# Attention turn: the segmented running-max scan is widened to two steps per edge, with its maxima buffers and step count laid out again to match

A Trainium2 kernel in raw Bass, reviewed for correctness before it was run.

## The reference

~~~python
import numpy as np
import jax
import jax.numpy as jnp
def _softmax(x, axis=-1):
    return jax.nn.softmax(x, axis=axis)
def _gelu(x):
    return jax.nn.gelu(x, approximate=True)
def _silu(x):
    return jax.nn.silu(x)
def _sigmoid(x):
    return jax.nn.sigmoid(x)
def _layernorm(x, axis=-1, eps=1e-05):
    m = jnp.mean(x, axis=axis, keepdims=True)
    v = jnp.var(x, axis=axis, keepdims=True)
    return (x - m) / jnp.sqrt(v + eps)
def _scatter_add(tgt, idx, src, axis=0):
    return tgt.at[idx].add(src)
def _segment_sum(src, seg, n):
    return jax.ops.segment_sum(src, seg, n)
kernel_name = 'mk_gnn_preln_d2_gnn_r16_6fbc54'
def setup_inputs(seed: int=0):
    np.random.seed(seed)
    _w = jnp.asarray
    def _rec_inputs():
        import jax
        import jax.numpy as jnp
        _gk = jax.random.key(seed)
        x = -0.000202 + 1 * jax.random.normal(jax.random.fold_in(_gk, 1), (6250, 64), jnp.float32)
        src = jax.random.randint(jax.random.fold_in(_gk, 2), (200000,), 0, 6250, jnp.int32)
        dst = jax.random.randint(jax.random.fold_in(_gk, 3), (200000,), 0, 6250, jnp.int32)
        _o = jnp.argsort(dst, stable=True)
        src = src[_o]
        dst = dst[_o]
        edge_attr_16 = 0.000312547 + 1.00004 * jax.random.normal(jax.random.fold_in(_gk, 11), (200000, 16), jnp.float32)
        return (x, src, dst, edge_attr_16)
    x, src, dst, edge_attr_16 = _rec_inputs()
    def _L0_gnn_setup():
        import jax, jax.numpy as jnp
        import numpy as np
        N = 6250
        E = 62500
        C = 64
        H = 4
        O = C // H
        NEG_SLOPE = 0.2
        def _gatv2_layer(x, src, dst, Wl, Wr, a, b):
            xl = (x @ Wl).reshape(N, H, O)
            xr = (x @ Wr).reshape(N, H, O)
            s = jax.nn.leaky_relu(xl[src] + xr[dst], NEG_SLOPE)
            e = jnp.einsum('eho,ho->eh', s, a)
            m = jax.ops.segment_max(e, dst, num_segments=N)
            ex = jnp.exp(e - m[dst])
            denom = jax.ops.segment_sum(ex, dst, num_segments=N)
            alpha = ex / (denom[dst] + 1e-16)
            out = jax.ops.segment_sum(xl[src] * alpha[:, :, None], dst, num_segments=N)
            return out.reshape(N, H * O) + b
        key = jax.random.key(seed)
        ks = jax.random.split(key, 14)
        x = jax.random.normal(ks[0], (N, C), dtype=jnp.float32)
        edge_index = jax.random.randint(ks[1], (2, E), 0, N, dtype=jnp.int64)
        s = 1.0 / np.sqrt(C)
        params = {}
        for l in range(3):
            params[f'Wl{l + 1}'] = jax.random.normal(ks[2 + 4 * l], (C, H * O), dtype=jnp.float32) * s
            params[f'Wr{l + 1}'] = jax.random.normal(ks[3 + 4 * l], (C, H * O), dtype=jnp.float32) * s
            params[f'a{l + 1}'] = jax.random.normal(ks[4 + 4 * l], (H, O), dtype=jnp.float32) * s
            params[f'b{l + 1}'] = jnp.zeros((H * O,), dtype=jnp.float32)
        return {'x': x, 'edge_index': edge_index, **params}
    _L0_gnn_all = _L0_gnn_setup()
    _L0_gnn_in = {k: v for k, v in _L0_gnn_all.items() if k in ('Wl1', 'Wr1', 'a1', 'b1', 'Wl2', 'Wr2', 'a2', 'b2', 'Wl3', 'Wr3', 'a3', 'b3')}
    del _L0_gnn_all
    def _L1_gnn_setup():
        import jax, jax.numpy as jnp
        import numpy as np
        N_NODES = 3125
        N_EDGES = 62500
        IN_SIZE = 64
        OUT_SIZE = 64
        EDGE_DIM = 16
        BN_EPS = 1e-05
        GIN_EPS = 0.0
        key = jax.random.key(seed)
        ks = jax.random.split(key, 10)
        s = 1.0 / np.sqrt(IN_SIZE)
        return {'x': jax.random.normal(ks[0], (N_NODES, IN_SIZE), dtype=jnp.float32), 'edge_index': jax.random.randint(ks[1], (2, N_EDGES), 0, N_NODES, dtype=jnp.int64), 'edge_attr': jax.random.normal(ks[2], (N_EDGES, EDGE_DIM), dtype=jnp.float32), 'W_edge': jax.random.uniform(ks[3], (IN_SIZE, EDGE_DIM), jnp.float32, -s, s), 'b_edge': jnp.zeros((IN_SIZE,), jnp.float32), 'W1': jax.random.uniform(ks[4], (OUT_SIZE, IN_SIZE), jnp.float32, -s, s), 'b1': jnp.zeros((OUT_SIZE,), jnp.float32), 'gamma': jnp.ones((OUT_SIZE,), jnp.float32), 'beta': jnp.zeros((OUT_SIZE,), jnp.float32), 'W2': jax.random.uniform(ks[5], (OUT_SIZE, OUT_SIZE), jnp.float32, -1.0 / np.sqrt(OUT_SIZE), 1.0 / np.sqrt(OUT_SIZE)), 'b2': jnp.zeros((OUT_SIZE,), jnp.float32)}
    _L1_gnn_all = _L1_gnn_setup()
    _L1_gnn_in = {k: v for k, v in _L1_gnn_all.items() if k in ('W_edge', 'b_edge', 'W1', 'b1', 'gamma', 'beta', 'W2', 'b2')}
    del _L1_gnn_all
    return {'x': x, 'src': src, 'dst': dst, 'edge_attr_16': edge_attr_16, 'L0_gnn_Wl1': _L0_gnn_in['Wl1'], 'L0_gnn_Wr1': _L0_gnn_in['Wr1'], 'L0_gnn_a1': _L0_gnn_in['a1'], 'L0_gnn_b1': _L0_gnn_in['b1'], 'L0_gnn_Wl2': _L0_gnn_in['Wl2'], 'L0_gnn_Wr2': _L0_gnn_in['Wr2'], 'L0_gnn_a2': _L0_gnn_in['a2'], 'L0_gnn_b2': _L0_gnn_in['b2'], 'L0_gnn_Wl3': _L0_gnn_in['Wl3'], 'L0_gnn_Wr3': _L0_gnn_in['Wr3'], 'L0_gnn_a3': _L0_gnn_in['a3'], 'L0_gnn_b3': _L0_gnn_in['b3'], 'L1_gnn_W_edge': _L1_gnn_in['W_edge'], 'L1_gnn_b_edge': _L1_gnn_in['b_edge'], 'L1_gnn_W1': _L1_gnn_in['W1'], 'L1_gnn_b1': _L1_gnn_in['b1'], 'L1_gnn_gamma': _L1_gnn_in['gamma'], 'L1_gnn_beta': _L1_gnn_in['beta'], 'L1_gnn_W2': _L1_gnn_in['W2'], 'L1_gnn_b2': _L1_gnn_in['b2']}
def reference(x, src, dst, edge_attr_16, L0_gnn_Wl1, L0_gnn_Wr1, L0_gnn_a1, L0_gnn_b1, L0_gnn_Wl2, L0_gnn_Wr2, L0_gnn_a2, L0_gnn_b2, L0_gnn_Wl3, L0_gnn_Wr3, L0_gnn_a3, L0_gnn_b3, L1_gnn_W_edge, L1_gnn_b_edge, L1_gnn_W1, L1_gnn_b1, L1_gnn_gamma, L1_gnn_beta, L1_gnn_W2, L1_gnn_b2):
    import jax
    import jax.numpy as jnp
    def _L0_gnn_ref(x, edge_index, Wl1, Wr1, a1, b1, Wl2, Wr2, a2, b2, Wl3, Wr3, a3, b3):
        import jax, jax.numpy as jnp
        import numpy as np
        N = 6250
        E = 62500
        C = 64
        H = 4
        O = C // H
        NEG_SLOPE = 0.2
        def _gatv2_layer(x, src, dst, Wl, Wr, a, b):
            xl = (x @ Wl).reshape(N, H, O)
            xr = (x @ Wr).reshape(N, H, O)
            s = jax.nn.leaky_relu(xl[src] + xr[dst], NEG_SLOPE)
            e = jnp.einsum('eho,ho->eh', s, a)
            m = jax.ops.segment_max(e, dst, num_segments=N)
            ex = jnp.exp(e - m[dst])
            denom = jax.ops.segment_sum(ex, dst, num_segments=N)
            alpha = ex / (denom[dst] + 1e-16)
            out = jax.ops.segment_sum(xl[src] * alpha[:, :, None], dst, num_segments=N)
            return out.reshape(N, H * O) + b
        src, dst = (edge_index[0], edge_index[1])
        h = jax.nn.relu(_gatv2_layer(x, src, dst, Wl1, Wr1, a1, b1))
        h = jax.nn.relu(_gatv2_layer(h, src, dst, Wl2, Wr2, a2, b2))
        h = _gatv2_layer(h, src, dst, Wl3, Wr3, a3, b3)
        return h
    def _L1_gnn_ref(x, edge_index, edge_attr, W_edge, b_edge, W1, b1, gamma, beta, W2, b2):
        import jax, jax.numpy as jnp
        import numpy as np
        N_NODES = 3125
        N_EDGES = 62500
        IN_SIZE = 64
        OUT_SIZE = 64
        EDGE_DIM = 16
        BN_EPS = 1e-05
        GIN_EPS = 0.0
        src = edge_index[0]
        dst = edge_index[1]
        ea = edge_attr @ W_edge.T + b_edge
        msg = jax.nn.relu(x[src] + ea)
        agg = jax.ops.segment_sum(msg, dst, num_segments=x.shape[0])
        h = (1.0 + GIN_EPS) * x + agg
        h = h @ W1.T + b1
        mean = jnp.mean(h, axis=0)
        var = jnp.var(h, axis=0)
        h = gamma * (h - mean) * jax.lax.rsqrt(var + BN_EPS) + beta
        h = jax.nn.relu(h)
        return h @ W2.T + b2
    edge_index = jnp.stack([src, dst])
    h = jnp.maximum(_layernorm(x, axis=-1), 0.0)
    x = x + _L0_gnn_ref(h, edge_index, L0_gnn_Wl1, L0_gnn_Wr1, L0_gnn_a1, L0_gnn_b1, L0_gnn_Wl2, L0_gnn_Wr2, L0_gnn_a2, L0_gnn_b2, L0_gnn_Wl3, L0_gnn_Wr3, L0_gnn_a3, L0_gnn_b3)
    h = jnp.maximum(_layernorm(x, axis=-1), 0.0)
    x = x + _L1_gnn_ref(h, edge_index, edge_attr_16, L1_gnn_W_edge, L1_gnn_b_edge, L1_gnn_W1, L1_gnn_b1, L1_gnn_gamma, L1_gnn_beta, L1_gnn_W2, L1_gnn_b2)
    return x
_drawn_inputs = setup_inputs
def setup_inputs(seed=0):
    import zlib
    import numpy as np
    out = dict(_drawn_inputs(seed))
    spreads = {'L0_gnn_b1': (0.0, 0.1),
     'L0_gnn_b2': (0.0, 0.1),
     'L0_gnn_b3': (0.0, 0.1),
     'L1_gnn_b_edge': (0.0, 0.1),
     'L1_gnn_b1': (0.0, 2.0),
     'L1_gnn_gamma': (1.0, 0.2),
     'L1_gnn_beta': (0.0, 0.1),
     'L1_gnn_b2': (0.0, 0.1)}
    factors = {'L0_gnn_Wr1': 200.0,
     'L0_gnn_a1': 2.777,
     'L0_gnn_Wr2': 200.0,
     'L0_gnn_a2': 64.0,
     'L0_gnn_Wr3': 200.0,
     'L0_gnn_a3': 200.0}
    for name, (base, spread) in spreads.items():
        noise = np.random.default_rng([zlib.crc32(name.encode()), seed]).standard_normal(out[name].shape)
        drawn = base * np.exp(spread * noise) if base else spread * noise
        out[name] = jnp.asarray(drawn.astype(out[name].dtype))
    for name, factor in factors.items():
        out[name] = (out[name] * factor).astype(out[name].dtype)
    return out
~~~

## The kernel before

This version passed the check below.

Parts that the change does not touch are left out, as marked.

~~~python
from contextlib import ExitStack
import numpy as np
import concourse.bass as bass
from concourse import mybir
ALU = mybir.AluOpType
ACT = mybir.ActivationFunctionType
AX = mybir.AxisListType
F32 = mybir.dt.float32
BF16 = mybir.dt.bfloat16
F32R = mybir.dt.float32r
I16 = mybir.dt.int16
I32 = mybir.dt.int32
P = 128
N, C, H, O = 6250, 64, 4, 16
E, KE = 200000, 16
LAYERS = 3
G = 16
J = 1568
TURNS = J // G
PAIRS = TURNS // 2
FETCHED = (4, 5)
PAIR = sum(FETCHED)
STEPS = TURNS + 2
STEP_PAIRS = PAIRS + 1
MOST = max(FETCHED)
SHARES = tuple(((0, n - 2), (n - 2, n)) for n in FETCHED)
SHARE_BANK = (0, MOST - 2)
GD = tuple(G - n for n in FETCHED)
AHEAD_AT = tuple(GD[0] - PAIR + k * FETCHED[0] for k in range(2))
EP = P * J
B = 49
NB = P * B
GB = 7
GROUPS = B // GB
EC = tuple(n * P for n in FETCHED)
HOT = tuple(GB * n for n in EC)
ECX, HOTX = max(EC), max(HOT)
PARTS = 2
BUILD_FIRST = 3
ROUND = 1.5 * 2.0 ** 23
G1 = G + 1
HO = O + 1
FO = 5
SUMS = (0, FO * 4, 36, 52, 68)
LIN_SUMS = (0, 22, 43, 64)
V = H * HO
TW = C + H
WW = TW + C
ROW = V + H
SR = 196
SROWS = EP // SR
ZERO_ROW = EP
NEG = -1.0e38
EPS = 1e-5
SLOPE = 0.2
LAST_PAD = N - (P - 1) * B
HALF_GB = GB // 2
COLS_G = (HALF_GB + 1) * P
LAST_GROUPS, LAST_REST = LAST_PAD // GB, LAST_PAD % GB
assert LAST_REST == 2 * HALF_GB
def build(nc, t):
    with ExitStack() as ctx:
        def sb(name, shape, dt=F32):
            return ctx.enter_context(nc.sbuf_tensor("sb_" + name, shape, dt))
        def sem(name):
            return ctx.enter_context(nc.semaphore(name))
        def two(name):
            return [sem(f"{name}{k}") for k in range(2)]
        xl_table = nc.dram_tensor("xl_table", (NB, TW), F32, kind="Internal").ap()
        xr_table = nc.dram_tensor("xr_table", (NB, C), F32, kind="Internal").ap()
        marks = nc.dram_tensor("marks", (EP + NB, C), F32, kind="Internal").ap()
        state_rows = nc.dram_tensor("state_rows", (EP + 1, ROW), F32, kind="Internal").ap()
        agg_rows = nc.dram_tensor("agg_rows", (EP + 1, C), F32, kind="Internal").ap()
        splitters = nc.dram_tensor("splitters", (SROWS,), I32, kind="Internal").ap()
        codes = nc.dram_tensor("codes", (STEPS, HOTX), I16, kind="Internal").ap()
        hots = nc.dram_tensor("hots", (STEPS, P, HOTX), BF16, kind="Internal").ap()
# ... lines 77 to 81 left out
        XR = sb("XR", [P, B, C])
# ... lines 83 to 89 left out
        with ExitStack() as early:
            hot_f = [early.enter_context(nc.sbuf_tensor(f"sb_hot_f{k}", [P, max(HOT[k], B * ROW)], F32)) for k in range(2)]
            wide = early.enter_context(nc.sbuf_tensor("sb_wide", [P, 2 * NB + 256], F32))
# ... lines 93 to 98 left out
        XL = hot_f[1][:, 0:B * TW].rearrange("p (b r) -> p b r", b=B)
# ... lines 100 to 149 left out
        ra = sb("ra", [P, 2, P])
        local = sb("local", [P, ROW])
        lane_no = sb("lane_no", [P, P])
        fix_part = sb("fix_part", [P, P])
        fix_block = sb("fix_block", [P, B])
        fix_mask = sb("fix_mask", [P, B])
        mm = sb("mm", [P, HO, H])
        mw = sb("mw", [P, 2, V])
        carry_in = sb("carry_in", [P, 2, V])
        idx = sb("idx", [P, 2, G], I32)
        xl = sb("xl", [P, 2, G, TW])
        mark = sb("mark", [P, 2, G, C])
        same_c = sb("same_c", [P, C, G])
        split_all = mark[:, 0].rearrange("p g c -> p (g c)").bitcast(I32)
        split_hit = mark[:, 1].rearrange("p g c -> p (g c)")
        xr_carry = sb("xr_carry", [P, C])
        neg_h = sb("neg_h", [P, H, G1])
        s = sb("s", [P, G, C])
        lr = sb("lr", [P, G, C])
        e_in = sb("e_in", [P, 2, H, G1])
        m_run = sb("m_run", [P, 2, H, G1])
        wf_arg = sb("wf_arg", [P, 2, H, G])
        v_in = sb("v_in", [P, V, G1])
        v_g = sb("v_g", [P, G, C])
        s_run = sb("s_run", [P, V, G1])
        turn_out = sb("turn_out", [P, 2, G, ROW])
        pe_src = s[0:STEPS].rearrange("p g c -> p (g c)")[:, 0:ECX].bitcast(I32)
        pe_tmp = lr[0:STEPS].rearrange("p g c -> p (g c)")[:, 0:ECX]
        out_flat = turn_out[:].rearrange("p k g r -> p (k g r)")
        src_r = out_flat[:, 0:3 * STEP_PAIRS * PAIR].rearrange("p (a n) -> p a n", a=3)
        pe_codes = [xl[0:STEPS, 1].rearrange("p g c -> p (g c)")[:, 0:3 * ECX // 2].bitcast(I16),
                    v_g[0:STEPS].rearrange("p g c -> p (g c)")[:, 0:3 * ECX // 2].bitcast(I16),
                    out_flat[0:STEPS, 3 * STEP_PAIRS * PAIR:3 * STEP_PAIRS * PAIR + ECX // 2].bitcast(I16)]
# ... lines 183 to 193 left out
        pG = ctx.enter_context(nc.psum_tensor("pG", [P, MOST, 512], F32))
        pT, pP = pG[:, 0:2, :], pG[:, 2:4, :]
        pB = ctx.enter_context(nc.psum_tensor("pB", [P, 1536], F32))
# ... lines 197 to 270 left out
        s_u, s_uc, s_sq, s_bnstd, s_bnp, s_y = (sem(n) for n in (
            "u_product", "u_copied", "u_squared", "bn_std_ready", "bn_params", "y_ready"))
        s_mean, s_total, s_fold = sem("mean_ready"), sem("totals_ready"), sem("halves_folded")
        s_o, s_final, s_result = sem("o_product"), sem("final_ready"), sem("result_out")
        def chain(eng, signal, base=0):
            count = [0]
            def done(ins):
                count[0] += 1
                ins.then_inc(signal, 1)
            def last():
                eng.wait_ge(signal, base + count[0])
            return done, last, count
        K_TURN, K_ENDS, K_NODE = 5, 10, 4 * GROUPS
        LAYER_ROWS = tuple(16 * (PAIRS * GD[k] - (PAIR, 0)[k]) for k in range(2))
        def rows_of(l, before, k):
            return l * LAYER_ROWS[k] + before * (16 * GD[k]) + 16 * (AHEAD_AT[0], GD[1])[k]
        block = ctx.enter_context(nc.Block())
        @block.sync
        def _(sp):
            sp.dma_start(dst_i, t["dst_edges"]).then_inc(s_dst, 16)
            sp.dma_start(dst_before_i, t["dst_before"]).then_inc(s_dst, 16)
            sp.dma_start(run_next[:, :], t["dst_next_run"]).then_inc(s_dst, 16)
            sp.dma_start(x[:].rearrange("p b c -> p (b c)"), t["x_nodes"].rearrange("(p b) c -> p (b c)", p=P)).then_inc(s_x, 16)
            sp.dma_start(ident[:, :], t["identity"]).then_inc(s_const, 16)
            sp.dma_start(node_no[:, :], t["node_no"]).then_inc(s_const, 16)
# ... lines 296 to 305 left out
            with sp.Fori(0, J * C // (B * C)) as i:
                sp.dma_start(marks_runs[:, bass.ds(i * (B * C), B * C)], zeros[:, 0:B * C]).then_inc(s_filled, 16)
            sp.dma_start(b_all[:, :], t["b_rows"].partition_broadcast(P)).then_inc(s_late, 16)
            for half in range(2):
# ... lines 310 to 331 left out
            def load_mark(turn, k):
                sp.dma_start(mark[:, k].rearrange("p g c -> p (g c)"),
                             marks_runs[:, bass.ds(turn * (G * C), G * C)]).then_inc(s_mark[k], 16)
            def load_attr(turn, k):
                sp.dma_start(attr[:, k, :], t["attr_t"][bass.ds(turn, 1)].rearrange("a p q -> (a p) q")).then_inc(s_attr[k], 16)
            def next_idx(l, before, turn, k):
                sp.wait_ge(s_xl[k], rows_of(l, before, k))
                sp.sem_inc(s_passed, 1)
                load_idx(turn, k)
            def load_idx(turn, k):
                sp.dma_start(idx[:, k, :], t["src_edges"][:, bass.ds(turn * G, G)]).then_inc(s_idx[k], 16)
            def load_hot(step, k):
                sp.dma_start(staged[k].rearrange("p m e -> p (m e)"),
                             hots[bass.ds(step, 1)].rearrange("a p e -> (a p) e")[:, 0:HOT[k]]).then_inc(s_hot_in[k], 16)
            def store_turn(turn_all, turn, k):
                sp.wait_ge(s_out, turn_all + 1)
                sp.sem_inc(s_passed, 1)
                sp.dma_start(state_runs[:, bass.ds(turn * (G * ROW), G * ROW)],
                             turn_out[:, k].rearrange("p g r -> p (g r)")).then_inc(s_stored[k], 16)
            def last_rows_copied(l):
                sp.wait_ge(s_last_out, l + 1)
# ... lines 353 to 364 left out
            def store_hot(step, k):
                sp.dma_start(hots[bass.ds(step, 1)].rearrange("a p e -> (a p) e")[:, 0:HOT[k]], staged[k].rearrange("p m e -> p (m e)")).then_inc(s_hot_out[k], 16)
            def load_code(stored, widened, step, k):
                sp.wait_ge(s_hot_out[k], stored * 16)
# ... lines 369 to 465 left out
        def _(pool):
# ... lines 467 to 477 left out
            pool.wait_ge(s_index, 1)
            def turn_gathers(use, k, blocks):
                pool.wait_ge(s_used[k], use)
                pool.wait_ge(s_idx[k], (use + 1) * 16)
# ... lines 482 to 524 left out
        def _(pe):
# ... lines 526 to 553 left out
            def attention_layer(l, first):
# ... lines 555 to 579 left out
                with pe.Fori(0, STEP_PAIRS) as i:
                    for k in range(2):
                        for q in range(2):
                            pe.wait_ge(s_wide[q], l * STEPS + 2 * i + (k + 1))
                            pe.sem_inc(s_passed, 1)
                            pe_gather(l * STEPS + 2 * i + k, q, k)
                pe.wait_ge(s_fin, l + 1)
                pe.sem_inc(s_passed, 1)
                pe.transpose(pT[0:V, 0, 0:P], fin_s[:, :], ident[:, :])
                pe.transpose(pT[0:V, 0, P:2 * P], fin_m[:].rearrange("p o h -> p (o h)"), ident[:, :]).then_inc(s_finT, 1)
                pe.wait_ge(s_rsc, l + 1)
                pe.sem_inc(s_passed, 1)
# ... lines 592 to 602 left out
            with pe.Fori(0, PAIRS) as i:
                for k in range(2):
# ... lines 605 to 618 left out
                    pe_gather(2 * i + (LAYERS * STEPS + k), 1, k, C)
            pe.wait_ge(s_fin, LAYERS + 1)
            pe.transpose(pT[0:C, 0, 0:P], fin_s[:, 0:C], ident[:, :]).then_inc(s_finT, 1)
            pe.wait_ge(s_rsc, LAYERS + 1)
# ... lines 623 to 655 left out
        def _(act):
            def copy(out, in_):
                return act.activation(out, in_, ACT.Copy)
            act.wait_ge(s_zero, 1)
# ... lines 660 to 668 left out
            def rows_copied(selected, used, q, k, n=TW, ahead=False):
                act.wait_ge(s_sel[q], selected)
                act.wait_ge(s_used[k], used)
                lo, hi, bank = share(k, q)
                buf, at = (0, AHEAD_AT[k]) if ahead else (k, GD[k])
                copy(xl[:, buf, at + lo:at + hi, 0:n], pG[:, bank:bank + hi - lo, 0:n]).then_inc(s_rows[q], 1)
            def turn_masks(i, k):
                copy(pick_turn[:, k, :, 0:FETCHED[k]], pick[:, :, bass.ds(i * PAIR + k * FETCHED[0], FETCHED[k])]).then_inc(s_mask, 1)
            def spread_same(scanned, turn):
                act.wait_ge(s_xr, scanned)
                copy(same_c[:, :, 1:G], same[:, bass.ds(turn, 1), 2:G1].to_broadcast([P, C, G - 1])).then_inc(s_same, 1)
            def spread_neg(turn):
                act.activation(neg_h[:, :, :], same[:, bass.ds(turn, 1), :].to_broadcast([P, H, G1]), ACT.Identity, bias=neg_col[:, 0:1], scale=-NEG).then_inc(s_e_carried, 1)
            def turn_marks(marked, k):
                act.wait_ge(s_mark[k], marked)
                copy(xr[:, :, 1:G].rearrange("p c g -> p g c"), mark[:, k, 1:G, :]).then_inc(s_xrin, 1)
            def widen(ready, filled, used, k, q, n=TW):
                act.wait_ge(ready[k], filled)
                act.sem_inc(s_passed, 1)
                act.wait_ge(s_pg[q], used)
                act.sem_inc(s_passed, 1)
                lo, hi, bank = share(k, q)
                copy(hot[k][:, :, lo * P:hi * P], staged[k][:, :, lo * P:hi * P]).then_inc(s_wide[q], 1)
            def widen_both(ready, filled, used, k, n=TW):
                for q in range(2):
# ... lines 694 to 696 left out
                if fresh:
                    widen(s_hot, i + (k + 3), used, 1 - k, 0)
                else:
                    widen(s_hot_in, (l * STEP_PAIRS + i) * 16 - (STEP_PAIRS - 3 - k) * 16, used, 1 - k, 0)
            def widen_second(l, i, k, fresh):
                used = l * STEPS + 2 * i + (k + 3)
                if fresh:
                    widen(s_hot, i + 3, used, k, 1)
                else:
                    widen(s_hot_in, (l * STEP_PAIRS + i) * 16 - (STEP_PAIRS - 3) * 16, used, k, 1)
            def hand_out_max(stored, k):
                act.wait_ge(s_stored[k], stored)
                copy(turn_out[:, k, :, V:ROW], m_run[:, k, :, 1:G1].rearrange("p h g -> p g h"))
            def hand_out_part(parts_done, k, lo, hi):
                act.wait_ge(s_first_sums, parts_done)
                return copy(turn_out[:, k, :, lo:hi], s_run[:, lo:hi, 1:G1].rearrange("p v g -> p g v"))
            def hand_out(all_done, k):
                act.wait_ge(s_sums, all_done)
                copy(turn_out[:, k, :, 0:V], s_run[:, :, 1:G1].rearrange("p v g -> p g v")).then_inc(s_out, 1)
            def hand_out_linear(all_done, stored, turn, k):
                act.wait_ge(s_sums, all_done)
                act.wait_ge(s_stored[k], stored)
                rows = turn_out[:, k].rearrange("p g r -> p (g r)")[:, 0:G * C]
                copy(rows.rearrange("p (g c) -> p g c", g=G), lin_run[:, :, 1:G1].rearrange("p c g -> p g c")).then_inc(s_out, 1)
                act.wait_ge(s_out, all_done)
                act.dma_start(agg_runs[:, bass.ds(turn * (G * C), G * C)], rows).then_inc(s_stored[k], 16)
            def sums_factors():
                act.activation(v_denom, wf_arg[:, 0], ACT.Exp)
                return act.activation(f_part[:, :, :, 1:G1], wf_arg[:, 1].unsqueeze(1).to_broadcast([P, FO, H, G]), ACT.Exp)
            def sums_carry():
                copy(v_in[:, :, 0:1], s_run[:, :, G:G1])
            def attention_turn(l, i, k, fresh=False, ahead=3):
                use = l * PAIRS + i
# ... lines 730 to 733 left out
                if not last:
                    act.wait_ge(s_added, turn_all + 1)
                    copy(xr_carry[:, :].unsqueeze(2), xr[:, :, G - 1:G]).then_inc(s_xr_carried, 1)
                act.wait_ge(s_args, turn_all + 1)
                act.activation(w_last if last else w_turn, wf_arg[:, 0], ACT.Exp).then_inc(s_w, 1)
                if last:
                    sums_factors().then_inc(s_f, 1)
                    act.wait_ge(s_f, turn_all + 1)
                    act.sem_inc(s_v, 1)
                    hand_out_max(use * 16, k)
                    for part in range(3):
                        ins = hand_out_part(l * 3 + (part + 1), k, SUMS[part], SUMS[part + 1])
                    ins.then_inc(s_out, 1)
                else:
                    act.wait_ge(s_xr_carried, l * (TURNS - 1) + turn + 1)
                    act.sem_inc(s_passed, 1)
                    turn_marks((use + k + 1) * 16, 1 - k)
                    act.wait_ge(s_used[k], use + 1)
                    sums_factors().then_inc(s_f, 1)
                    rows_copied(selected, use + k, 0, 1 - k)
                    copy(v_turn[:, 0:C, :].rearrange("p c g -> p g c"), v_g[:].rearrange("p g (h o) -> p g o h", h=H)).then_inc(s_v, 1)
                    copy(e_in[:, 0, :, 0:1], m_run[:, k, :, G:G1])
                    spread_neg(turn + 1)
                    if ahead >= 2:
                        widen_second(l, i, k, fresh)
                        spread_same(turn_all + 2, turn + 2)
                        turn_masks(i + 2, k)
                    rows_copied(selected, use + k, 1, 1 - k)
                if not last:
                    act.wait_ge(s_sums, turn_all + 1)
                    sums_carry()
                    hand_out_max(use * 16, k)
                    hand_out(turn_all + 1, k)
                if ahead >= 3:
                    widen_first(l, i, k, fresh)
            def attention_layer(l, fresh):
                for g in range(GROUPS):
                    act.wait_ge(s_hT, l * GROUPS + (g + 1))
                    copy(hT[:, 0:4, :], pT[0:C, 0, :].rearrange("p (i q) -> p i q", i=4))
                    copy(hT[:, 4:GB, :], pT[0:C, 1, 0:3 * P].rearrange("p (i q) -> p i q", i=3)).then_inc(s_hTc, 1)
                    act.wait_ge(s_pp, l * GROUPS + (g + 1))
                    for lo, both in ((0, pG[:, 2, 0:3 * WW]), (3, pG[:, 3, 0:3 * WW]), (6, pB[:, 0:WW])):
# ... lines 776 to 827 left out
            def low_part(g):
                act.wait_ge(s_left, g + 1)
                copy(xl_part[1][:, g * GB * TW:(g + 1) * GB * TW], left).then_inc(s_parts, 1)
            for g in range(GROUPS):
                sl = slice(g * GB, (g + 1) * GB)
# ... lines 833 to 841 left out
                act.wait_ge(s_gin, g + 1)
                copy(xl_part[0][:, g * GB * TW:(g + 1) * GB * TW], XL[:, sl, :].rearrange("p b c -> p (b c)")).then_inc(s_high, 1)
            low_part(GROUPS - 1)
            def linear_carry(turn):
                copy(same_part.rearrange("p (c g) -> p c g", g=G1), same[:, bass.ds(turn, 1), :].to_broadcast([P, LIN_SUMS[1], G1]))
                copy(v_lin[:, :, 0:1], lin_run[:, :, G:G1]).then_inc(s_same, 1)
            def relu_rows(turn, turn_all):
                act.wait_ge(s_sums, turn_all)
# ... lines 850 to 895 left out
            def squares(g):
                act.wait_ge(s_mean, 2)
                act.wait_ge(s_uc, g + 1)
                sl = slice(g * COLS_G, (g + 1) * COLS_G)
                act.activation(zT[:, sl], uT[:, sl], ACT.Square, bias=bn[:, 2:3]).then_inc(s_sq, 1)
            for g in range(GROUPS):
                act.wait_ge(s_zT, g + 1)
                copy(z4[:, g, 0:HALF_GB, :].rearrange("c j q -> c (j q)"), pT[:, 0, 0:HALF_GB * P])
                copy(z4[0:C, g, HALF_GB, :], pT[0:C, 0, HALF_GB * P:COLS_G]).then_inc(s_zTc, 1)
                if g:
                    squares(g - 1)
                act.wait_ge(s_u, g + 1)
                act.activation(uT[:, g * COLS_G:(g + 1) * COLS_G], pP[:, 0, :], ACT.Identity, bias=cols[:, 0:1]).then_inc(s_uc, 1)
            squares(GROUPS - 1)
            act.wait_ge(s_bnstd, 1)
            act.activation(bn[:, 5:6], bn[:, 4:5], ACT.Sqrt).then_inc(s_bnstd, 1)
            act.wait_ge(s_bnp, 1)
            for g in range(GROUPS):
                sl = slice(g * COLS_G, (g + 1) * COLS_G)
                act.activation(zT[:, sl], uT[:, sl], ACT.Relu, bias=bn[:, 8:9], scale=bn[:, 7:8]).then_inc(s_y, 1)
        @block.vector
        def _(dve):
            tt, ts, cp, red = dve.tensor_tensor, dve.tensor_scalar, dve.tensor_copy, dve.tensor_reduce
            def over(ap, n):
                return ap.unsqueeze(len(ap.shape)).to_broadcast(list(ap.shape) + [n])
            def blocks(ap, n):
                return ap.unsqueeze(1).to_broadcast([P, n] + list(ap.shape[1:]))
            done, last, steps = chain(dve, s_pro)
            def layernorm(dst, src, std_before, done, last):
                done(red(stat[:, 0, :], src, AX.X, ALU.add)); last()
                done(ts(stat[:, 0, :], stat[:, 0, :], 1.0 / C, None, ALU.mult)); last()
                centred = XL[:, :, 0:C]
                done(tt(centred, src, over(stat[:, 0, :], C), ALU.subtract)); last()
                done(tt(dst, centred, centred, ALU.mult)); last()
                done(red(stat[:, 1, :], dst, AX.X, ALU.add)); last()
                ts(stat[:, 1, :], stat[:, 1, :], 1.0 / C, EPS, ALU.mult, ALU.add).then_inc(s_std, 1)
                dve.wait_ge(s_std, std_before + 2)
                done(dve.reciprocal(stat[:, 3, :], stat[:, 2, :])); last()
                return dve.scalar_tensor_tensor(out=dst, in0=centred, scalar=0.0, in1=over(stat[:, 3, :], C),
                                                op0=ALU.max, op1=ALU.mult)
            dve.memset(node_rows, 0.0).then_inc(s_zero, 1)
            dve.memset(w1_pair[:], 0.0)
            dve.memset(w2_pair[:], 0.0)
            dve.memset(w_blk[:], 0.0).then_inc(s_wblk0, 1)
            dve.memset(group_sum[:], 0.0)
            dve.memset(group_sq[:], 0.0)
            dve.memset(f_flat, 0.0)
            dve.memset(same_c[:, :, 0:1], 0.0)
            dve.memset(same[:, :, 0:1], 0.0)
            dve.memset(neg_col[:, :], NEG)
            dve.memset(rs[:], 0.0)
            dve.memset(rm[:], NEG)
            dve.memset(floor_all[:, 0:LAYERS - 1], 0.0)
            dve.memset(floor_all[:, LAYERS - 1:LAYERS], -3.0e38)
            dve.memset(next_lane[:], 0.0)
            dve.wait_ge(s_dst, 48)
            cp(split_s[:, :], dst_i.rearrange("p (k r) -> p k r", r=SR)[:, :, SR - 1]).then_inc(s_split, 1)
            grid = "p (n g) -> p n g"
            done(tt(same[:, :, 1:G1], dst_i.rearrange(grid, g=G), dst_before_i.rearrange(grid, g=G), ALU.is_equal)); last()
            cp(run_first[:, :], dst_i[:, 0:1])
            cp(run_f[:, 0:1], dst_i[:, 0:1])
            cp(run_f[:, 1:2], dst_before_i[:, 0:1])
            cp(run_f[:, 2:3], dst_i[:, J - 1:J])
            done(cp(run_f[:, 3:4], run_next[:, 0:1])); last()
            cp(cont_in[:, 0, :], run_f[:, 1:2].to_broadcast([P, P]))
            cp(cont_in[:, 1, :], run_f[:, 2:3].to_broadcast([P, P])).then_inc(s_contT, 1)
            done(tt(split_hit[:, 0:SROWS], dst_i[:, 0:SROWS], run_f[:, 0:1].to_broadcast([P, SROWS]), ALU.is_equal)); last()
            done(red(run_f[:, 4:5], split_hit[:, 0:SROWS], AX.X, ALU.add)); last()
            rest = J - SROWS
            done(tt(split_hit[:, 0:rest], dst_i[:, SROWS:J], run_f[:, 0:1].to_broadcast([P, rest]), ALU.is_equal)); last()
            done(red(run_f[:, 5:6], split_hit[:, 0:rest], AX.X, ALU.add)); last()
            dve.wait_ge(s_const, 80)
# ... lines 968 to 979 left out
            done(tt(cont[:, :], cont[:, :], pT[:, 0, P:2 * P], ALU.is_equal)); last()
            ts(cont_neg[:, :], cont[:, :], -NEG, NEG, ALU.mult, ALU.add).then_inc(s_contT, 1)
            dve.wait_ge(s_src, 32)
            for n_i, tmp, out in ((pe_src, pe_tmp, None), (pe_src_r, src_r_flat, src_r_flat)):
# ... lines 984 to 1010 left out
            for g in range(GROUPS):
# ... lines 1012 to 1015 left out
                done(ts(part, part, float(SROWS - 1), None, ALU.min)); last()
                cp(search_row[:, g * GB:(g + 1) * GB], part).then_inc(s_srow, 1)
                if g >= 2:
                    count_searched(g - 2)
# ... lines 1020 to 1073 left out
            def cut_parts(g, base):
# ... lines 1075 to 1078 left out
                done(tt(left, src, xl_part[0][:, sl].bitcast(F32), ALU.subtract)); last()
                cp(xl_part[1][:, sl], left).then_inc(s_parts, 1)
            def begin_xr(turn_all, turn, k, carried):
                dve.wait_ge(s_xrin, turn_all + 1)
# ... lines 1083 to 1086 left out
            def scan_xr(turn_all):
                dve.wait_ge(s_xr_begun, turn_all + 1)
                dve.wait_ge(s_same, turn_all + 1)
                xr_flat = xr.rearrange(flat3)
                dve.tensor_tensor_scan(xr_flat, same_c[:].rearrange(flat3), xr_flat, 0.0, ALU.mult, ALU.add).then_inc(s_xr, 1)
            def scan_sums(factors, lo, hi):
                return dve.tensor_tensor_scan(s_run[:, lo:hi, :].rearrange(flat3), factors[:, 0:(hi - lo) * G1],
# ... lines 1094 to 1099 left out
            def attention_turn(l, i, k, last=False, build=False):
                use = l * PAIRS + i
                turn = 2 * i + k
                turn_all = l * TURNS + 2 * i + k
                step_all = l * STEPS + 2 * i + (k + 2)
                done, steps_done, steps = chain(dve, s_turn, turn_all * K_TURN)
                dve.wait_ge(s_xr, turn_all + 1)
                for q in range(2):
                    dve.wait_ge(s_rows[q], step_all + 1)
                dve.wait_ge(s_xl[k], rows_of(l, i, k))
                tt(s[:], xl[:, k, :, 0:C], xr.rearrange("p c g -> p g c"), ALU.add).then_inc(s_added, 1)
                dve.wait_ge(s_added, turn_all + 1)
                done(dve.scalar_tensor_tensor(out=lr[:], in0=s[:], scalar=0.0, in1=blocks(a_turn, G), op0=ALU.max, op1=ALU.mult)); steps_done()
                e_turn = e_in[:, 0, :, 1:G1]
                done(red(e_turn.rearrange("p h g -> p g h"), lr[:].rearrange("p g (h o) -> p g h o", h=H), AX.X, ALU.add)); steps_done()
                done(tt(e_turn, e_turn, xl[:, k, :, C:TW].rearrange("p g h -> p h g"), ALU.add)); steps_done()
                dve.wait_ge(s_e_carried, turn_all + 1)
                done(dve.tensor_tensor_scan(m_run[:, k].rearrange(flat3), neg_h[:].rearrange(flat3), e_in[:, 0].rearrange(flat3),
                                            0.0, ALU.add, ALU.max)); steps_done()
                done(tt(e_in[:, 1, :, 1:G1], m_run[:, k, :, 0:G], neg_h[:, :, 1:G1], ALU.add)); steps_done()
                tt(wf_arg[:], e_in[:, :, :, 1:G1], blocks(m_run[:, k, :, 1:G1], 2), ALU.subtract).then_inc(s_args, 1)
                xl_heads = xl[:, k, :, 0:C].rearrange("p g (h o) -> p g h o", h=H)
                weights = over((w_last if last else w_turn).rearrange("p h g -> p g h"), O)
                if last:
                    dve.wait_ge(s_w, turn_all + 1)
                    dve.wait_ge(s_v, turn_all)
                    tt(v_heads, xl_heads, weights, ALU.mult).then_inc(s_used[k], 1)
                    dve.wait_ge(s_used[k], use + 1)
                    dve.wait_ge(s_f, turn_all + 1)
                    dve.wait_ge(s_v, turn_all + 1)
                    dve.wait_ge(s_out, turn_all)
                    for part in range(3):
                        scan_sums(f_flat, SUMS[part], SUMS[part + 1]).then_inc(s_first_sums, 1)
                    scan_sums(f_flat, SUMS[3], SUMS[4]).then_inc(s_sums, 1)
                else:
# ... lines 1135 to 1166 left out
                    scan_sums(f_flat, SUMS[1], SUMS[2])
                    dve.wait_ge(s_pick, picks + 4)
                    dve.sem_inc(s_passed, 1)
                    select_stage(1 - k, 1, 2).then_inc(s_sel[1], 1)
                    scan_sums(f_flat, SUMS[2], SUMS[3])
                    scan_sums(f_flat, SUMS[3], SUMS[4]).then_inc(s_sums, 1)
                assert steps[0] == K_TURN, steps[0]
            def attention_layer(l, build, nodes=True):
                for g in range(GROUPS):
                    dve.wait_ge(s_xlxr, l * GROUPS + (g + 1))
                    cut_parts(g, l * (2 * GROUPS))
                ts(a_turn, a_all[:, bass.ds(l * C, C)], 1.0 - SLOPE, None, ALU.mult)
                dve.memset(e_in[:, 0, :, 0:1], NEG)
                dve.memset(v_in[:, :, 0:1], 0.0)
                for step in range(3):
                    for q in range(2):
                        select_rows(l * STEPS + (step + 1), l * STEPS + (step + 1), l * (2 * STEPS) + (2 * step + q), step % 2, q)
                    if build:
                        codes_here(1 + step // 2, step % 2)
                        build_one_hot(step % 2, 0, GB).then_inc(s_hot[step % 2], 1)
                dve.wait_ge(s_xr_first, (l + 1) * 16)
                cp(xr_carry[:, :], xr_first[:, :]).then_inc(s_start, 1)
                dve.wait_ge(s_start, l + 1)
                dve.sem_inc(s_passed, 1)
                begin_xr(l * TURNS, slice(0, 1), 0, None)
# ... lines 1192 to 1201 left out
                dve.wait_ge(s_stored[1], (l * PAIRS + (PAIRS - 1)) * 16)
                cp(turn_out[:, 1, :, SUMS[3]:V], s_run[:, SUMS[3]:V, 1:G1].rearrange("p v g -> p g v")).then_inc(s_last_out, 1)
                run_ends(l)
                if nodes:
                    node_groups(l)
            def spread(lo, hi, n=V):
                sl = slice(lo * GB, hi * GB)
                tt(spread_mend[:, sl, 0:n], mend_p[:, 0:n].unsqueeze(1).to_broadcast([P, (hi - lo) * GB, n]),
                   over(fix_block[:, sl], n), ALU.mult).then_inc(s_mend, 1)
            def fix_group(l, g, n=V):
                sl = slice(g * GB, (g + 1) * GB)
                dve.wait_ge(s_nrow[g], (l + 1) * (16 * GB))
                dve.sem_inc(s_passed, 1)
                dve.wait_ge(s_fix, l * GROUPS + (g + 1))
                dve.sem_inc(s_passed, 1)
                dve.copy_predicated(node_rows[:, sl, 0:n], over(fix_mask[:, sl].bitcast(I32), n), pF[:, :, 0:n]).then_inc(s_fixed, 1)
                dve.wait_ge(s_fixed, l * GROUPS + (g + 1))
            def run_ends(l):
                done, last, steps = chain(dve, s_ends, l * K_ENDS)
                done(cp(fin_s[:, :], s_run[:, :, G]))
                cp(fin_m[:], blocks(m_run[:, 1, :, G], HO)).then_inc(s_fin, 1)
                last()
                dve.wait_ge(s_finT, l + 1)
                done(dve.tensor_tensor_scan(rm[0:V, 1:P + 1], cont_neg[0:V, :], pT[0:V, 0, P:2 * P], NEG, ALU.add, ALU.max)); last()
                done(tt(ra[0:V, 0, :], rm[0:V, 0:P], rm[0:V, 1:P + 1], ALU.subtract)); last()
                done(tt(ra[0:V, 0, :], ra[0:V, 0, :], cont_neg[0:V, :], ALU.add)); last()
                tt(ra[0:V, 1, :], pT[0:V, 0, P:2 * P], rm[0:V, 1:P + 1], ALU.subtract).then_inc(s_rarg, 1)
                dve.wait_ge(s_rexp, l + 1)
                done(tt(rt[0:V, :], rt[0:V, :], pT[0:V, 0, 0:P], ALU.mult)); last()
                dve.tensor_tensor_scan(rs[0:V, 1:P + 1], rf[0:V, :], rt[0:V, :], 0.0, ALU.mult, ALU.add).then_inc(s_rsc, 1)
                dve.wait_ge(s_rback, l + 1)
                done(cp(carry_in[:], pP[:, 0, 0:2 * P].rearrange("p (a v) -> p a v", a=2)[:, :, 0:V])); last()
                dve.wait_ge(s_local, (l + 1) * 16)
                carried_m = carry_in[:, 1, :].rearrange("p (o h) -> p o h", h=H)
                local_m = blocks(local[:, V:ROW], HO)
                done(tt(mm[:], carried_m, local_m, ALU.max)); last()
                mw_h = mw[:].rearrange("p a (o h) -> p a o h", h=H)
                tt(mw_h[:, 0], local_m, mm[:], ALU.subtract)
                tt(mw_h[:, 1], carried_m, mm[:], ALU.subtract).then_inc(s_marg, 1)
                dve.wait_ge(s_mexp, l + 1)
                done(tt(mw[:, 0, :], mw[:, 0, :], local[:, 0:V], ALU.mult))
# ... lines 1243 to 1247 left out
            def node_groups(l):
                cp(row_p, b_all[:, bass.ds(l * C, C)])
                done, last, steps = chain(dve, s_node, l * K_NODE)
                for g in range(GROUPS):
# ... lines 1252 to 1258 left out
                    done(tt(h[:, sl, :], h[:, sl, :], blocks(row_p, GB), ALU.add)); last()
                    ts(h[:, sl, :], h[:, sl, :], floor_all[:, bass.ds(l, 1)], None, ALU.max).then_inc(s_h, 1)
                assert steps[0] == K_NODE, steps[0]
            dve.wait_ge(s_late, 144)
# ... lines 1263 to 1273 left out
            def left_part(g):
                dve.wait_ge(s_high, g + 1)
                dve.wait_ge(s_parts, LAYERS * GROUPS + g)
                src = XL[:, g * GB:(g + 1) * GB, :].rearrange("p b c -> p (b c)")
                tt(left, src, xl_part[0][:, g * GB * TW:(g + 1) * GB * TW].bitcast(F32), ALU.subtract).then_inc(s_left, 1)
            def input_group(g):
                sl = slice(g * GB, (g + 1) * GB)
# ... lines 1281 to 1291 left out
                centred = XL[:, sl, 0:C]
                tt(centred, x[:, sl, :], over(mean_p, C), ALU.subtract).then_inc(s_centred, 1)
                dve.memset(XL[:, sl, C:TW], 0.0)
                if g:
# ... lines 1296 to 1302 left out
                done(dve.scalar_tensor_tensor(out=h[:, sl, :], in0=centred, scalar=0.0, in1=over(rstd_p, C),
                                              op0=ALU.max, op1=ALU.mult)); last()
                tt(centred, h[:, sl, :], blocks(row_p, GB), ALU.add).then_inc(s_gin, 1)
            for g in range(GROUPS):
                input_group(g)
# ... lines 1308 to 1341 left out
            cp(turn_out[:, 1].rearrange("p g r -> p (g r)")[:, 0:G * C].rearrange("p (g c) -> p g c", g=G)[:, :, LIN_SUMS[2]:C],
               lin_run[:, LIN_SUMS[2]:C, 1:G1].rearrange("p c g -> p g c")).then_inc(s_last_out, 1)
            cp(fin_s[:, 0:C], lin_run[:, :, G]).then_inc(s_fin, 1)
            dve.wait_ge(s_finT, LAYERS + 1)
            dve.tensor_tensor_scan(rs[0:C, 1:P + 1], cont[0:C, :], pT[0:C, 0, 0:P], 0.0, ALU.mult, ALU.add).then_inc(s_rsc, 1)
# ... lines 1347 to 1398 left out
def kernel(**inputs):
# ... lines 1400 to 1444 left out
    t = {k: nc.dram_tensor(k, v.shape, mybir.dt.from_np(v.dtype), kind="ExternalInput").ap() for k, v in data.items()}
    t["out"] = nc.dram_tensor("out", (NB, C), F32, kind="ExternalOutput").ap()
# ... lines 1447 to 1450 left out
~~~

## The change

The attention turn needs, for each edge and head, the running maximum and the previous maximum after the run-boundary penalty. The change lets one `tensor_tensor_scan` produce both by giving each edge two positions: `passed` adds the boundary penalty, and `reached` takes the maximum with the edge's score. A separate vector instruction and its wait leave the critical chain, so `K_TURN` falls from 5 to 4. `e_in` and both `m_run` buffers move into one tensor, `maxima`, so that a single strided view, `terms_and_passed`, supplies both inputs of the exponent.

~~~diff
--- before.py
+++ after.py
@@ -38,8 +38,11 @@
 PARTS = 2
 BUILD_FIRST = 3
 ROUND = 1.5 * 2.0 ** 23
 G1 = G + 1
+GX = 2 * G + 1
+HX = H * GX
+LOWEST = -3.0e38
 HO = O + 1
 FO = 5
 SUMS = (0, FO * 4, 36, 52, 68)
 LIN_SUMS = (0, 22, 43, 64)
@@ -162,13 +165,22 @@
         same_c = sb("same_c", [P, C, G])
         split_all = mark[:, 0].rearrange("p g c -> p (g c)").bitcast(I32)
         split_hit = mark[:, 1].rearrange("p g c -> p (g c)")
         xr_carry = sb("xr_carry", [P, C])
-        neg_h = sb("neg_h", [P, H, G1])
+        neg_h = sb("neg_h", [P, H, GX])
         s = sb("s", [P, G, C])
         lr = sb("lr", [P, G, C])
-        e_in = sb("e_in", [P, 2, H, G1])
-        m_run = sb("m_run", [P, 2, H, G1])
+        maxima = sb("maxima", [P, 2 + 4 * HX])
+        e_in = maxima[:, 0:HX].rearrange("p (h x) -> p h x", h=H)
+        m_run = [maxima[:, at:at + HX].rearrange("p (h x) -> p h x", h=H) for at in (HX + 1, 2 * HX + 1)]
+        m_last = [m_run[k][:, :, GX - 1:GX] for k in range(2)]
+        def reached(ap):
+            return ap[:, :, 1:GX].rearrange("p h (g t) -> p h g t", t=2)[:, :, :, 1]
+        def passed(ap):
+            return ap[:, :, 1:GX].rearrange("p h (g t) -> p h g t", t=2)[:, :, :, 0]
+        def terms_and_passed(k):
+            both = maxima[:, 2:2 + 2 * (k + 1) * HX].rearrange("p (a r) -> p a r", a=2)[:, :, 0:HX]
+            return both.rearrange("p a (h x) -> p a h x", h=H)[:, :, :, 0:2 * G].rearrange("p a h (g t) -> p a h g t", t=2)[:, :, :, :, 0]
         wf_arg = sb("wf_arg", [P, 2, H, G])
         v_in = sb("v_in", [P, V, G1])
         v_g = sb("v_g", [P, G, C])
         s_run = sb("s_run", [P, V, G1])
@@ -279,9 +291,9 @@
                 ins.then_inc(signal, 1)
             def last():
                 eng.wait_ge(signal, base + count[0])
             return done, last, count
-        K_TURN, K_ENDS, K_NODE = 5, 10, 4 * GROUPS
+        K_TURN, K_ENDS, K_NODE = 4, 10, 4 * GROUPS
         LAYER_ROWS = tuple(16 * (PAIRS * GD[k] - (PAIR, 0)[k]) for k in range(2))
         def rows_of(l, before, k):
             return l * LAYER_ROWS[k] + before * (16 * GD[k]) + 16 * (AHEAD_AT[0], GD[1])[k]
         block = ctx.enter_context(nc.Block())
@@ -677,9 +689,9 @@
             def spread_same(scanned, turn):
                 act.wait_ge(s_xr, scanned)
                 copy(same_c[:, :, 1:G], same[:, bass.ds(turn, 1), 2:G1].to_broadcast([P, C, G - 1])).then_inc(s_same, 1)
             def spread_neg(turn):
-                act.activation(neg_h[:, :, :], same[:, bass.ds(turn, 1), :].to_broadcast([P, H, G1]), ACT.Identity, bias=neg_col[:, 0:1], scale=-NEG).then_inc(s_e_carried, 1)
+                act.activation(passed(neg_h), same[:, bass.ds(turn, 1), 1:G1].to_broadcast([P, H, G]), ACT.Identity, bias=neg_col[:, 0:1], scale=-NEG).then_inc(s_e_carried, 1)
             def turn_marks(marked, k):
                 act.wait_ge(s_mark[k], marked)
                 copy(xr[:, :, 1:G].rearrange("p c g -> p g c"), mark[:, k, 1:G, :]).then_inc(s_xrin, 1)
             def widen(ready, filled, used, k, q, n=TW):
@@ -705,9 +717,9 @@
                 else:
                     widen(s_hot_in, (l * STEP_PAIRS + i) * 16 - (STEP_PAIRS - 3) * 16, used, k, 1)
             def hand_out_max(stored, k):
                 act.wait_ge(s_stored[k], stored)
-                copy(turn_out[:, k, :, V:ROW], m_run[:, k, :, 1:G1].rearrange("p h g -> p g h"))
+                copy(turn_out[:, k, :, V:ROW], reached(m_run[k]).rearrange("p h g -> p g h"))
             def hand_out_part(parts_done, k, lo, hi):
                 act.wait_ge(s_first_sums, parts_done)
                 return copy(turn_out[:, k, :, lo:hi], s_run[:, lo:hi, 1:G1].rearrange("p v g -> p g v"))
             def hand_out(all_done, k):
@@ -751,9 +763,9 @@
                     act.wait_ge(s_used[k], use + 1)
                     sums_factors().then_inc(s_f, 1)
                     rows_copied(selected, use + k, 0, 1 - k)
                     copy(v_turn[:, 0:C, :].rearrange("p c g -> p g c"), v_g[:].rearrange("p g (h o) -> p g o h", h=H)).then_inc(s_v, 1)
-                    copy(e_in[:, 0, :, 0:1], m_run[:, k, :, G:G1])
+                    copy(e_in[:, :, 0:1], m_last[k])
                     spread_neg(turn + 1)
                     if ahead >= 2:
                         widen_second(l, i, k, fresh)
                         spread_same(turn_all + 2, turn + 2)
@@ -942,8 +954,11 @@
             dve.memset(f_flat, 0.0)
             dve.memset(same_c[:, :, 0:1], 0.0)
             dve.memset(same[:, :, 0:1], 0.0)
             dve.memset(neg_col[:, :], NEG)
+            dve.memset(reached(neg_h), 0.0)
+            dve.memset(neg_h[:, :, 0:1], NEG)
+            dve.memset(passed(e_in), LOWEST)
             dve.memset(rs[:], 0.0)
             dve.memset(rm[:], NEG)
             dve.memset(floor_all[:, 0:LAYERS - 1], 0.0)
             dve.memset(floor_all[:, LAYERS - 1:LAYERS], -3.0e38)
@@ -1109,16 +1124,15 @@
                 dve.wait_ge(s_xl[k], rows_of(l, i, k))
                 tt(s[:], xl[:, k, :, 0:C], xr.rearrange("p c g -> p g c"), ALU.add).then_inc(s_added, 1)
                 dve.wait_ge(s_added, turn_all + 1)
                 done(dve.scalar_tensor_tensor(out=lr[:], in0=s[:], scalar=0.0, in1=blocks(a_turn, G), op0=ALU.max, op1=ALU.mult)); steps_done()
-                e_turn = e_in[:, 0, :, 1:G1]
+                e_turn = reached(e_in)
                 done(red(e_turn.rearrange("p h g -> p g h"), lr[:].rearrange("p g (h o) -> p g h o", h=H), AX.X, ALU.add)); steps_done()
                 done(tt(e_turn, e_turn, xl[:, k, :, C:TW].rearrange("p g h -> p h g"), ALU.add)); steps_done()
                 dve.wait_ge(s_e_carried, turn_all + 1)
-                done(dve.tensor_tensor_scan(m_run[:, k].rearrange(flat3), neg_h[:].rearrange(flat3), e_in[:, 0].rearrange(flat3),
+                done(dve.tensor_tensor_scan(m_run[k].rearrange(flat3), neg_h[:].rearrange(flat3), e_in.rearrange(flat3),
                                             0.0, ALU.add, ALU.max)); steps_done()
-                done(tt(e_in[:, 1, :, 1:G1], m_run[:, k, :, 0:G], neg_h[:, :, 1:G1], ALU.add)); steps_done()
-                tt(wf_arg[:], e_in[:, :, :, 1:G1], blocks(m_run[:, k, :, 1:G1], 2), ALU.subtract).then_inc(s_args, 1)
+                tt(wf_arg[:], terms_and_passed(k), blocks(reached(m_run[k]), 2), ALU.subtract).then_inc(s_args, 1)
                 xl_heads = xl[:, k, :, 0:C].rearrange("p g (h o) -> p g h o", h=H)
                 weights = over((w_last if last else w_turn).rearrange("p h g -> p g h"), O)
                 if last:
                     dve.wait_ge(s_w, turn_all + 1)
@@ -1175,9 +1189,9 @@
                 for g in range(GROUPS):
                     dve.wait_ge(s_xlxr, l * GROUPS + (g + 1))
                     cut_parts(g, l * (2 * GROUPS))
                 ts(a_turn, a_all[:, bass.ds(l * C, C)], 1.0 - SLOPE, None, ALU.mult)
-                dve.memset(e_in[:, 0, :, 0:1], NEG)
+                dve.memset(e_in[:, :, 0:1], NEG)
                 dve.memset(v_in[:, :, 0:1], 0.0)
                 for step in range(3):
                     for q in range(2):
                         select_rows(l * STEPS + (step + 1), l * STEPS + (step + 1), l * (2 * STEPS) + (2 * step + q), step % 2, q)
@@ -1218,9 +1232,9 @@
                 dve.wait_ge(s_fixed, l * GROUPS + (g + 1))
             def run_ends(l):
                 done, last, steps = chain(dve, s_ends, l * K_ENDS)
                 done(cp(fin_s[:, :], s_run[:, :, G]))
-                cp(fin_m[:], blocks(m_run[:, 1, :, G], HO)).then_inc(s_fin, 1)
+                cp(fin_m[:], blocks(m_last[1].rearrange("p h x -> p (h x)"), HO)).then_inc(s_fin, 1)
                 last()
                 dve.wait_ge(s_finT, l + 1)
                 done(dve.tensor_tensor_scan(rm[0:V, 1:P + 1], cont_neg[0:V, :], pT[0:V, 0, P:2 * P], NEG, ALU.add, ALU.max)); last()
                 done(tt(ra[0:V, 0, :], rm[0:V, 0:P], rm[0:V, 1:P + 1], ALU.subtract)); last()
~~~

## The check

The check is the build for the chip, then a run in the instruction-level simulator with its race detector on. The run must end, and the outputs must be finite and agree with the reference within bounds. The ways it can end:

A. it passes
B. a data race: two accesses to the same memory (SBUF, PSUM or DRAM) that nothing orders, a PSUM bank conflict among them
C. a semaphore race: a wait that different increments can meet, or an increment or clear that is not ordered with a wait and can change what the wait sees
D. deadlock or hang: instructions wait on each other for ever, whether the build finds the cycle, the simulator stops, or the run times out
E. NaN or inf turns up in an output or on the way
F. wrong values: finite, but they differ from the reference by more than the check allows
G. a read of memory that was never written or still holds another tile's data, or an access out of bounds
H. the build refuses the kernel: no space, an operand or instruction that the hardware rules do not allow, or a check of the builder such as low-precision accumulation
I. the chip stops the program with an error

## The review, before the run

**Layout.** G=16, so GX=33 and HX=132. `e_in` is `maxima` 0..131, `m_run[0]` is 133..264 and `m_run[1]` is 265..396. The tensor has 530 columns.

`terms_and_passed(0)` starts at 2 with a block step of 132:
- Block 0 reads 2+33h+2g, which is `e_in` position 2+2g, a `reached` slot.
- Block 1 reads 134+33h+2g, which is `m_run[0]` position 1+2g, a `passed` slot.

For k=1 the block step is 264. Block 1 starts at 266, which is position 1 of `m_run[1]`. The slice ends at 2+4·132=530, exactly the width. The largest in-block offset is 99+30=129, so nothing crosses into a neighbour. The views have at most three free dimensions, as the old broadcast operand did.

**Scan meaning.** Position 0 adds NEG and takes the carry, as before. The `passed` slot gives max(m_prev + {0, NEG}, -3e38), and the `reached` slot gives max(that + 0, e). The lowest sum is NEG+NEG = -2e38, at the first edge of a layer. That is finite and above LOWEST. The next step lifts the state to a real score, so penalties never accumulate. `wf_arg[:,1]` equals the old difference, and its exponential goes to 0 at a boundary.

**Initialisation.** All 33 positions per head of each scan input are written:
- `neg_h`: `reached` and position 0 by the new prologue memsets, `passed` by `spread_neg`.
- `e_in`: `passed` by `dve.memset(passed(e_in), LOWEST)`, position 0 by the layer memset or the ACT copy, `reached` by the reduce and add.

Later visible writes never touch the constant slots. The prologue's completed waits follow the memsets.

**Vector ordering.** Four `done` calls remain in the visible turn and the assert demands 4. The last-turn branch, shown whole, adds none and previously met 5. The other branch had to meet 5 too, so it adds none either. The scan is followed by `steps_done()` before `wf_arg` reads it. `s_turn` bases use `K_TURN` by name.

**ACT against Vector.**
- `copy(e_in[:, :, 0:1], m_last[k])` and `spread_neg(turn + 1)` come after ACT's wait on `s_args`, hence after the scan.
- The next scan waits on `s_e_carried`, signalled after that copy.
- Even if Vector wrote `reached(e_in)` of the next turn while ACT writes position 0, the two writes would share no element. The sets {2..32}+33h and {33h} are disjoint.
- `hand_out_max` reads `m_run[k]` while the next scan writes `m_run[1-k]`, a disjoint range. Reuse two turns later is ordered through `s_e_carried`, since ACT is in order.

**Consumers.** `hand_out_max` takes the `reached` slots. The carry and `fin_m` take position 32, the last `reached` slot. Shapes match: [P,G,H], [P,H,1] and [P,HO,H].

**PSUM and DMA.** Neither is touched by the change.

**Doubtful places.**
- `m_last[1].rearrange("p h x -> p (h x)")` merges a step of 33 with a trailing dimension of size 1. This is legal if the builder ignores size-1 dimensions. A strict contiguity test would refuse it.
- SBUF grows by 256 bytes for `neg_h` and 1032 for the maxima, 1288 bytes per partition. The Trainium skill's SBUF page gives about 208 KiB usable on trn2. The whole allocation is not visible, though leaving 133 columns unused at the end of `maxima` suggests room.
- `neg_h` and `e_in` now hold constants for the whole kernel. An unseen alias using them as scratch between layers would destroy those constants. The visible scratch aliases use `s`, `lr`, `xl`, `v_g`, `mark` and `turn_out` instead. `same_c`, allocated just before this area, already holds a lasting zero column, so overlap with the early-scope tensors is unlikely.

The least trust belongs to the size-1 merge in `run_ends`, then to the space. Arithmetic, counts and ordering close.

A 0.77, B 0.03, C 0.01, D 0.02, E 0.02, F 0.04, G 0.02, H 0.08, I 0.01
Forecast: A

## The result

The version passed the check. It also gave the right result on a Trainium2 chip.

## An earlier try

An earlier version of this change failed with a data race:

~~~text
RaceCondition: Single-core race (core 0)
WRITE(sb_neg_h) without proper synchronization with prior op WRITE(sb_neg_h) which is DVE instruction #11, but this WRITE is only synchronized with DVE instructions through #0.
Prior Instruction I-4023 : DVE Memset out=[dt.float32@sb_neg_h_set:[[132, 128], [1, 132]]] mode=Const constant=0 
Current Instruction I-4024 : DVE Memset out=[dt.float32@sb_neg_h_set:[[132, 128], [33, 4]]] mode=Const constant=4271273625 
~~~

From that version to this one:

~~~diff
--- before.py
+++ after.py
@@ -949,19 +949,19 @@
             dve.memset(w1_pair[:], 0.0)
             dve.memset(w2_pair[:], 0.0)
             dve.memset(w_blk[:], 0.0).then_inc(s_wblk0, 1)
             dve.memset(group_sum[:], 0.0)
             dve.memset(group_sq[:], 0.0)
             dve.memset(f_flat, 0.0)
             dve.memset(same_c[:, :, 0:1], 0.0)
             dve.memset(same[:, :, 0:1], 0.0)
             dve.memset(neg_col[:, :], NEG)
-            dve.memset(neg_h[:], 0.0)
+            dve.memset(reached(neg_h), 0.0)
             dve.memset(neg_h[:, :, 0:1], NEG)
             dve.memset(passed(e_in), LOWEST)
             dve.memset(rs[:], 0.0)
             dve.memset(rm[:], NEG)
             dve.memset(floor_all[:, 0:LAYERS - 1], 0.0)
             dve.memset(floor_all[:, LAYERS - 1:LAYERS], -3.0e38)
             dve.memset(next_lane[:], 0.0)
             dve.wait_ge(s_dst, 48)
             cp(split_s[:, :], dst_i.rearrange("p (k r) -> p k r", r=SR)[:, :, SR - 1]).then_inc(s_split, 1)
~~~

## Which parts matter

Each of these was run through the same check:

- the change without its part at lines 681 to 709 (from `act.activation(neg_h[:, :, :], same[:, bass.ds(turn, 1), :].to_broadca`) of the kernel before: was refused by the build ("AssertionError: activation free size mismatch: AP[0] has 132 elements per partition, AP[1] has 68 elements per partition /   line 667, in build: @block.scalar /   line 837, in _: attention_layer(0, True)")
- the change without its part at lines 755 to 946 (from `copy(e_in[:, 0, :, 0:1], m_run[:, k, :, G:G1])`) of the kernel before: was refused by the build ("IndexError: too many indices for AP: access pattern is 3-dimensional, but 4 were indexed /   line 667, in build: @block.scalar /   line 837, in _: attention_layer(0, True)")
- the change without its part at lines 1179 to 1222 (from `dve.memset(e_in[:, 0, :, 0:1], NEG)`) of the kernel before: was refused by the build ("IndexError: too many indices for AP: access pattern is 3-dimensional, but 4 were indexed /   line 1461, in kernel: build(nc, t) /   line 928, in build: @block.vector")

## Why

The riskiest place is the set of prologue memsets on `neg_h`, and the earlier try decides it. That try ran `dve.memset(neg_h[:], 0.0)` and then `dve.memset(neg_h[:, :, 0:1], NEG)` with no wait between them.

The tool message gives the two patterns per partition. The first, `[1, 132]`, covers all 132 columns. The second, `[33, 4]`, covers columns 0, 33, 66 and 99, so the two overlap. The second write was "only synchronized with DVE instructions through #0", while the first was "DVE instruction #11". Both run on the vector engine, and program order did not count as an ordering.

The passing version writes `dve.memset(reached(neg_h), 0.0)`. Those are columns 33h+2, 33h+4, up to 33h+32, which never meet column 33h. The `passed` columns are left to `spread_neg`. Three disjoint sets need no order among themselves. The neighbouring `floor_all` memsets already follow this pattern.

The second place is the joint view. `e_in` begins at column 0 of `maxima`, and the `m_run` buffers begin at `HX + 1` = 133 and `2 * HX + 1` = 265. `terms_and_passed` starts at column 2, which is `reached` slot 0 of `e_in`. One block later it stands at column 134 for k=0 or 266 for k=1, which is position 1 of the `m_run` buffer, a `passed` slot. The spare column 132 makes one stride serve both. With `m_run[0]` at 132, the second block would land on `reached`, the second argument would be zero and every carry factor of the k=0 turns would be one (not run).

The third place is the numbers. A `reached` step adds 0.0 and takes the maximum with the score. A `passed` step adds 0 or NEG and takes the maximum with `LOWEST`. The lowest sum is NEG+NEG = -2e38, above -3e38, so the clamp never acts and the old values are reproduced. A zero in those `e_in` slots would have clamped negative maxima upward (not run).

The fourth place is the hand-over between engines. `copy(e_in[:, :, 0:1], m_last[k])` precedes `spread_neg(turn + 1)` on the scalar engine, and that call raises `s_e_carried`. The next scan waits with `dve.wait_ge(s_e_carried, turn_all + 1)`. The rewrite of `passed(neg_h)` follows the scalar engine's wait on `s_args`, which is raised after the scan has finished. Four `done` calls remain, and `assert steps[0] == K_TURN, steps[0]` would refuse the build if the constant had stayed at 5 (not run).

The three runs with a part left out were all refused by the build. One met a size mismatch of 132 against 68 elements. The other two met a four-index access on a three-dimensional view. They show that the old accesses of `neg_h` and `e_in` cannot stand beside the new layout; each refusal names one access, so the other consumers in those parts were not tested alone. They say nothing about `LOWEST`, the zero slots or the spare column, because none of them reached the simulator. The second of these parts also holds the memsets, but its quoted refusal is the index error, so the memsets were not tested alone.

The evidence does not show the omitted lines, among them the first `spread_neg` of each layer. The pass implies that it is ordered and complete. No speed figure is shown.

## On a chip

Correctness is not left to inference here, since the result states that the version was also right on a Trainium2 chip; one good run samples only some timings, and no timing is shown. The VectorE page of the Trainium skill says that back-to-back vector instructions without a semaphore can read stale data, so the `steps_done()` wait between the scan and `wf_arg` matters on silicon too.

## The review in hindsight

The forecast was right. The deciding step was the column count of `maxima`: blocks at 2 and 134 for k=0, 2 and 266 for k=1, with 129 as the largest offset. With it went the list of who writes each of the 33 positions per head.

There is one real gap. The review says "`neg_h`: `reached` and position 0 by the new prologue memsets" and "The prologue's completed waits follow the memsets". Those sentences settle that every slot is written and that later users come after. They do not say why two memsets on one tensor, with no wait between them, are safe against each other. That is where the earlier try failed. The answer was within reach from the positions already listed: even columns from 2 upward for `reached` against column 0 of each head, so the writes are disjoint.

The least trust went to the size-1 merge in `m_last[1].rearrange("p h x -> p (h x)")` and to space. Both were reasonable to flag with the builder and the full allocation unseen, and both built.

## What to carry to other kernels

When a buffer starts to hold constant slots among slots rewritten every turn, list the columns of each initialising write and check that unordered ones are disjoint. Filling the whole buffer and then patching part of it, both on the vector engine, is a write-after-write race even though it is one engine, unless a wait or an explicit drain between the two writes shows that the first has completed; the race detector stopped the earlier try on exactly that. When a tile's shape changes, update every consumer together: each partial version run here was refused by the build.
